# A change to a kernel

A Trainium2 kernel in raw Bass. Each change is traced through the code before it is run; then its result is given, and at the end why.

## The inputs

From the reference program:

~~~python
kernel_name = 'mk_decoder_preln_d1_seqx_r4_de9f5f'
~~~

The reference program's inputs, by name, type and shape:

~~~text
x: float32 [16, 128, 256]
ctx_512: float32 [16, 128, 128]
L0_attn_Wq: float32 [8, 16, 256, 64]
L0_attn_bq: float32 [8, 16, 64]
L0_attn_Wk: float32 [8, 16, 256, 64]
L0_attn_bk: float32 [8, 16, 64]
L0_attn_Wv: float32 [8, 16, 256, 64]
L0_attn_bv: float32 [8, 16, 64]
L0_attn_Wo: float32 [8, 1024, 256]
L0_attn_bo: float32 [8, 256]
L0_attn_ln1_s: float32 [8, 256]
L0_attn_ln1_b: float32 [8, 256]
L0_attn_W1: float32 [8, 256, 1024]
L0_attn_b1: float32 [8, 1024]
L0_attn_W2: float32 [8, 1024, 256]
L0_attn_b2: float32 [8, 256]
L0_attn_ln2_s: float32 [8, 256]
L0_attn_ln2_b: float32 [8, 256]
L0_xattn_Wq: float32 [256, 256]
L0_xattn_bq: float32 [256]
L0_xattn_Wk: float32 [128, 256]
L0_xattn_bk: float32 [256]
L0_xattn_Wv: float32 [128, 256]
L0_xattn_bv: float32 [256]
L0_xattn_Wo: float32 [256, 256]
L0_xattn_bo: float32 [256]
L0_ffn_gate_w: float32 [8, 256]
L0_ffn_shared_gate: float32 [512, 256]
L0_ffn_shared_up: float32 [512, 256]
L0_ffn_shared_down: float32 [256, 512]
L0_ffn_r_gate: float32 [8, 512, 256]
L0_ffn_r_up: float32 [8, 512, 256]
L0_ffn_r_down: float32 [8, 256, 512]
~~~

## The kernel

This version passes the check below. Parts that the changes do not touch are left out, as marked.

~~~python
from contextlib import ExitStack
import concourse.bass as bass
from concourse import mybir
F32 = mybir.dt.float32
F32R = mybir.dt.float32r
U32 = mybir.dt.uint32
I32 = mybir.dt.int32
ALU = mybir.AluOpType
ACT = mybir.ActivationFunctionType
AX = mybir.AxisListType
P = 128
SEQS, SEQ, D = 16, 128, 256
KD = D // P
LAYERS, HEADS, HK, F = 8, 16, 64, 1024
HC = F // P
TS = 4
TOK = TS * SEQ
TILES = SEQS // TS
LAST = LAYERS * TILES
# ... lines 20 to 27 left out
def spread(ap, w):
    return ap.unsqueeze(2).to_broadcast([ap.shape[0], ap.shape[1], w])
# ... lines 30 to 33 left out
def attention_stack(nc, X, ident, x, Wq, bq, Wk, bk, Wv, bv, Wo, bo, s1, c1, W1, b1, W2, b2, s2, c2):
    with ExitStack() as ctx:
        def sb(name, shape, dt=F32):
            return ctx.enter_context(nc.sbuf_tensor(name, shape, dt))
        def sem(name):
            return ctx.enter_context(nc.semaphore(name))
# ... lines 40 to 47 left out
        BNEG = sb("BNEG", [P, 3, HC])
# ... lines 49 to 73 left out
        MV = sb("MV", [P, 2, TS, 2])
        RSTD = sb("RSTD", [P, 2, TS])
# ... lines 76 to 92 left out
        k_mm, v_mm, q_mm, y_mm, yt_mm, x1t_mm, h_mm, z_mm, zt_mm, xt_mm = (
            sem(n) for n in ("k_mm", "v_mm", "q_mm", "y_mm", "yt_mm", "x1t_mm", "h_mm", "z_mm", "zt_mm", "xt_mm"))
# ... lines 95 to 110 left out
        def _(sp):
# ... lines 112 to 134 left out
            def load_ln(dst, scale, bias, layer, done):
                sp.dma_start(dst[:, 0, :], scale[bass.ds(layer, 1), :].to_broadcast([P, D])).then_inc(done, 16)
                sp.dma_start(dst[:, 1, :], bias[bass.ds(layer, 1), :].to_broadcast([P, D])).then_inc(done, 16)
# ... lines 138 to 186 left out
        def _(pool):
            def split_piece(layer, k, first):
# ... lines 189 to 201 left out
                nc.gpsimd.tensor_tensor(hi, src, ONE[:, :].to_broadcast(src.shape), ALU.mult).then_inc(w_hi, 1)
                pool.wait_ge(w_hi, layer * PIECES + (k + 1))
                nc.gpsimd.tensor_tensor(lo, src, hi.bitcast(F32), ALU.subtract).then_inc(w_lo, 1)
            def rstd(out, var, eps, var_sem, var_value, done, value):
                pool.wait_ge(var_sem, var_value)
                nc.gpsimd.tensor_tensor(out, var, eps[:, 0:out.shape[1]], ALU.add).then_inc(done, 1)
# ... lines 208 to 222 left out
            def attend(l, t, c):
# ... lines 224 to 228 left out
                nc.gpsimd.tensor_tensor(r3, r3, spread(CE[:, e, :], SEQ), ALU.mult).then_inc(att_s, 1)
# ... lines 230 to 232 left out
                nc.gpsimd.tensor_tensor(ATT[:, c, :].rearrange("p (b s) -> p b s", b=TS), r3,
                                        spread(CC[:, e, :], SEQ), ALU.add).then_inc(att, 1)
            def slot(l, t, first=False, load=True):
# ... lines 236 to 243 left out
                for c in range(1, HC):
# ... lines 245 to 252 left out
                    if c == HC - 1 and not first:
# ... lines 254 to 260 left out
                        nc.gpsimd.tensor_tensor(rw, rw, bcast(LN2P[:, 0, :], TS), ALU.mult).then_inc(xn_s, 1)
                        pool.wait_ge(xn_s, g)
                        nc.gpsimd.tensor_tensor(X[:, w * TS:(w + 1) * TS, :], rw, bcast(LN2P[:, 1, :], TS),
                                                ALU.add).then_inc(xn, 1)
# ... lines 265 to 283 left out
        def _(pe):
            def split_product(out, whi, wlo, xhi, xlo):
                for kc in range(KD):
                    nc.tensor.matmul(out, whi[:, kc, :], xhi[:, kc, :], start=(kc == 0), stop=False)
                    nc.tensor.matmul(out, whi[:, kc, :], xlo[:, kc, :], start=False, stop=False)
                    ins = nc.tensor.matmul(out, wlo[:, kc, :], xhi[:, kc, :], start=False, stop=(kc == KD - 1))
                return ins
            def project(l, t, c, free):
                g = l * TILES + t
                if c == 0:
                    pe.wait_ge(xt_hi, g + 1)
                    pe.wait_ge(xt_lo, g + 1)
                if t == 0:
                    pe.wait_ge(w_lo, l * PIECES + (c + 1))
                for m, done in enumerate((k_mm, v_mm, q_mm)):
                    for s, value in free[m:m + 1]:
                        pe.wait_ge(s, value)
                    split_product(PS[:, 3 * (c % 2) + m, :], WHI[:, c, m], WLO[:, c, m],
                                  XTHI[:, t % 2], XTLO[:, t % 2]).then_inc(done, 1)
            def after_chunk(n):
                return [(rk, n - 1), (kv_sum, n - 1), (rq, n - 1)]
            def input_fm(j, t):
                pe.wait_ge(xn, j + 1)
                for kc in range(KD):
                    for b in range(TS):
                        ins = nc.tensor.transpose(Yfm[:, kc, b * P:(b + 1) * P],
                                                  X[:, t * TS + b, kc * P:(kc + 1) * P], ident[:, :])
                ins.then_inc(xt_mm, 1)
            def to_tm(done, value, transposed):
                pe.wait_ge(done, value)
                for b in range(TS):
                    for kc in range(KD):
                        ins = nc.tensor.transpose(Ytm[:, b, kc * P:(kc + 1) * P], T[:, kc, b * P:(b + 1) * P],
# ... lines 317 to 335 left out
            def slot(l, t, first=False):
# ... lines 337 to 340 left out
                tile, more, after = exists(l, t), exists(l, t + 1), exists(l, t + 2)
                if more:
                    free = after_chunk(n + 1) if first else [(h_act, n - HC - 1), (h_act, n - HC), (h_act, n - HC - 2)]
                    project(nl, nt, 1, free)
                if tile:
                    inputs = g + 3 if after else LAST
                    pe.wait_ge(xt_hi, inputs)
                    pe.wait_ge(xt_lo, inputs)
# ... lines 349 to 352 left out
                if more:
                    project(nl, nt, 2, after_chunk(n + 2))
                if tile:
                    down(WO, ATT, 1).then_inc(y_mm, 1)
                if more:
                    project(nl, nt, 3, after_chunk(n + 3))
                if tile:
                    to_tm(y_act, g + 1, yt_mm)
                if more:
                    project(nl, nt, 4, after_chunk(n + 4))
# ... lines 363 to 370 left out
                if more:
                    project(nl, nt, 5, after_chunk(n + 5))
                if not first:
                    down(W2S, H, 1).then_inc(z_mm, 1)
                if more:
                    project(nl, nt, 6, after_chunk(n + 6))
                if not first:
                    to_tm(z_act, g, zt_mm)
                if more:
                    project(nl, nt, 7, after_chunk(n + 7))
                if tile:
# ... lines 382 to 384 left out
                    for kc in range(KD):
                        for b in range(TS):
                            ins = nc.tensor.transpose(Yfm[:, kc, b * P:(b + 1) * P],
                                                      R[:, t % 2, b, kc * P:(kc + 1) * P], ident[:, :])
                    ins.then_inc(x1t_mm, 1)
                if after:
                    al, at = slot_of(l, t + 2)
                    project(al, at, 0, after_chunk(n + HC))
# ... lines 393 to 401 left out
            for c in range(HC):
                project(0, 0, c, after_chunk(c) if c >= 2 else [])
# ... lines 404 to 406 left out
            project(0, 1, 0, after_chunk(HC))
            slot(0, 0, first=True)
            with pe.Fori(0, LAYERS - 1, 1) as l:
# ... lines 410 to 414 left out
        def _(act):
            def chunk(l, t, c):
# ... lines 417 to 424 left out
                if not (type(n) is int and n < 2):
                    act.wait_ge(kv_sum, n - 1)
                nc.scalar.activation(EK[:, p, :], PS[:, half, :], ACT.Relu, scale=-1.0,
                                     bias=BNEG[:, 0, c:c + 1]).then_inc(nk, 1)
                nc.scalar.activation(RK[:, p, :], PS[:, half, :], ACT.Relu, bias=BA[:, 0, c:c + 1]).then_inc(rk, 1)
                act.wait_ge(nk, n + 1)
                nc.scalar.activation(EK[:, p, :], EK[:, p, :], ACT.Exp, scale=-1.0).then_inc(ek, 1)
                act.wait_ge(q_mm, n + 1)
                if not (type(n) is int and n < IRING):
                    act.wait_ge(recip, n - (IRING - 1))
                nc.scalar.activation(EQ[:, c % IRING, :], PS[:, half + 2, :], ACT.Relu, scale=-1.0,
                                     bias=BNEG[:, 2, c:c + 1]).then_inc(nq, 1)
                if not (type(n) is int and n < 2):
                    act.wait_ge(denom, n - 1)
                nc.scalar.activation(RQ[:, p, :], PS[:, half + 2, :], ACT.Relu, bias=BA[:, 2, c:c + 1]).then_inc(rq, 1)
                act.wait_ge(nq, n + 1)
                nc.scalar.activation(EQ[:, c % IRING, :], EQ[:, c % IRING, :], ACT.Exp, scale=-1.0).then_inc(eq, 1)
            def invert(l, t, c):
                n, e = (l * TILES + t) * HC + c, c % IRING
                act.wait_ge(denom, n + 1)
                if not (type(n) is int and n < IRING):
# ... lines 446 to 448 left out
                nc.scalar.activation(INV[:, e, :], INV[:, e, :], ACT.Exp, scale=-1.0).then_inc(inv, 1)
            def attention_tables():
                nc.scalar.preload_act_table_set("natural_log_exp_and_others")
            def input_hi(j, t):
                act.wait_ge(xt_mm, j + 1)
                nc.scalar.copy(XTHI[:, t % 2, :, :], Yfm[:, :, :]).then_inc(xt_hi, 1)
            def gelu_down(mm, bias, bias_in, done, l, t, value):
# ... lines 456 to 458 left out
                for m in range(KD):
                    ins = nc.scalar.activation(T[:, m, :], Yfm[:, m, :], ACT.Gelu_apprx_tanh, bias=bias[:, m:m + 1])
                ins.then_inc(done, 1)
            def hidden(l, t, g):
                if t == 0:
                    act.wait_ge(b1_in, (l + 1) * 16)
                for m in range(HC):
                    act.wait_ge(h_mm, g * HC + (m + 1))
                    nc.scalar.activation(H[:, m, :], PS[:, 3 + m % 3, :], ACT.Gelu_apprx_tanh,
                                         bias=B1[:, m:m + 1]).then_inc(h_act, 1)
            def slot(l, t, first=False):
# ... lines 470 to 496 left out
                if tile:
                    act.wait_ge(x1t_mm, g + 1)
                    nc.scalar.copy(X1HI[:, :, :], Yfm[:, :, :]).then_inc(x1_hi, 1)
# ... lines 500 to 522 left out
            with act.Fori(0, LAYERS - 1, 1) as l:
# ... lines 524 to 528 left out
        def _(dve):
            def seq(b):
                return slice(b * SEQ, (b + 1) * SEQ)
            def keys(l, t, c):
# ... lines 533 to 535 left out
                nc.vector.tensor_scalar(EK[:, p, :], EK[:, p, :], -1.0, 1.0, ALU.add, ALU.add).then_inc(k_exp, 1)
                dve.wait_ge(rk, n + 1)
                dve.wait_ge(k_exp, n + 1)
                for b in range(TS):
                    ins = nc.vector.scalar_tensor_tensor(RK[:, p, seq(b)], RK[:, p, seq(b)], 0.0, EK[:, p, seq(b)],
                                                         ALU.add, ALU.add, accum_out=SUMK[:, p, b:b + 1])
                ins.then_inc(k_sum, 1)
                dve.wait_ge(v_mm, n + 1)
# ... lines 544 to 546 left out
                for b in range(TS):
                    ins = nc.vector.scalar_tensor_tensor(EK[:, p, seq(b)], PS[:, half + 1, seq(b)], BA[:, 1, c:c + 1],
                                                         RK[:, p, seq(b)], ALU.add, ALU.mult,
# ... lines 550 to 553 left out
                nc.vector.reciprocal(RSK[:, p, :], SUMK[:, p, :]).then_inc(stat, 1)
                dve.wait_ge(stat, n * 5 + 2)
                nc.vector.tensor_scalar(ES[:, p, :], RSK[:, p, :], EPS_ATT, None, ALU.mult).then_inc(stat, 1)
                dve.wait_ge(kv_sum, n + 1)
                if not (type(n) is int and n < IRING):
                    dve.wait_ge(att, n - (IRING - 1))
                nc.vector.tensor_tensor(CC[:, e, :], KVS[:, p, :], RSK[:, p, :], ALU.mult).then_inc(stat, 1)
                dve.wait_ge(stat, n * 5 + 4)
                nc.vector.tensor_tensor(CE[:, e, :], CC[:, e, :], ES[:, p, :], ALU.mult).then_inc(stat, 1)
            def queries(l, t, c):
# ... lines 564 to 566 left out
                nc.vector.tensor_scalar(EQ[:, e, :], EQ[:, e, :], -1.0, 1.0, ALU.add, ALU.add).then_inc(q_exp, 1)
                if not (type(n) is int and n < 1):
# ... lines 569 to 572 left out
                for b in range(TS):
                    ins = nc.vector.scalar_tensor_tensor(EQ[:, e, seq(b)], EQ[:, e, seq(b)], ES[:, p, b:b + 1],
                                                         RQ[:, p, seq(b)], ALU.add, ALU.add)
                ins.then_inc(denom, 1)
                if not (type(n) is int and n < 1):
                    inverses(n - 1, (c - 1) % HC)
            def residues(n, c):
                e = c % IRING
                dve.wait_ge(inv, n + 1)
                nc.vector.tensor_tensor(EQ[:, e, :], EQ[:, e, :], INV[:, e, :], ALU.mult).then_inc(residue, 1)
            def inverses(n, c):
                e = c % IRING
                dve.wait_ge(residue, n + 1)
                nc.vector.scalar_tensor_tensor(INV[:, e, :], EQ[:, e, :], 2.0, INV[:, e, :], ALU.subtract,
                                               ALU.mult).then_inc(recip, 1)
            def input_lo(j, t):
                dve.wait_ge(xt_hi, j + 1)
                nc.vector.tensor_tensor(XTLO[:, t % 2, :, :], Yfm[:, :, :], XTHI[:, t % 2, :, :].bitcast(F32),
                                        ALU.subtract).then_inc(xt_lo, 1)
            def residual(w, value, mm, add, res):
                dve.wait_ge(mm, value)
                nc.vector.tensor_tensor(R[:, w, :, :], Ytm[:, :, :], add, ALU.add).then_inc(res, 1)
            def statistics(w, value, stats, means, res, i):
# ... lines 596 to 601 left out
                for b in range(TS):
                    ins = nc.vector.bn_aggr(MV[:, i, b, :], ST[:, b, :])
                ins.then_inc(means, 1)
            def normed(w, value, means, rstds, done, i):
                dve.wait_ge(rstds, 2 * value)
                dve.wait_ge(means, value)
                for b in range(TS):
                    ins = nc.vector.tensor_scalar(R[:, w, b, :], R[:, w, b, :], MV[:, i, b, 0:1], RSTD[:, i, b:b + 1],
                                                  ALU.subtract, ALU.mult)
                ins.then_inc(done, 1)
            def slot(l, t, first=False):
# ... lines 613 to 624 left out
                if tile:
                    dve.wait_ge(xn, g + 3)
                    residual(t % 2, g + 1, yt_mm, X[:, tt * TS:(tt + 1) * TS, :], res1)
# ... lines 628 to 631 left out
                if tile:
                    normed(t % 2, g + 1, mv1, r1, n1, 0)
                if more:
                    queries(nl, nt, 4)
                if tile:
# ... lines 637 to 640 left out
                    nc.vector.tensor_tensor(rt, rt, bcast(LN1P[:, 0, :], TS), ALU.mult).then_inc(n1, 1)
                    dve.wait_ge(n1, 2 * g + 2)
                    nc.vector.tensor_tensor(rt, rt, bcast(LN1P[:, 1, :], TS), ALU.add).then_inc(x1, 1)
# ... lines 644 to 653 left out
                if tile:
                    dve.wait_ge(x1_hi, g + 1)
                    nc.vector.tensor_tensor(X1LO[:, :, :], Yfm[:, :, :], X1HI[:, :, :].bitcast(F32),
                                            ALU.subtract).then_inc(x1_lo, 1)
# ... lines 658 to 661 left out
                if not first:
                    normed(w, g, mv2, r2, n2, 1)
# ... lines 664 to 669 left out
            for t in range(TILES):
                if t % 2 == 0:
                    dve.wait_ge(x_in[t // 2], 32)
                for b in range(t * TS, (t + 1) * TS):
                    ins = nc.vector.bn_stats(ST0[:, b, :], X[:, b, :])
# ... lines 675 to 688 left out
            with dve.Fori(0, LAYERS - 1, 1) as l:
# ... lines 690 to 693 left out
XH, XK = 16, 16
CH = P // XK
CTX = 128
def cross_attention(nc, X, ident, x, ctx_in, Wq, bq, Wk, bk, Wv, bv, Wo, bo):
    with ExitStack() as ctx:
        def sb(name, shape, dt=F32):
            return ctx.enter_context(nc.sbuf_tensor(name, shape, dt))
        def sem(name):
            return ctx.enter_context(nc.semaphore(name))
        XIN = sb("XIN", [P, SEQS, D])
        CTXS = sb("CTXS", [P, SEQS, CTX])
        WQ = sb("XWQ", [P, KD, D])
        WK = sb("XWK", [P, D])
        WV = sb("XWV", [P, D])
        WOX = sb("XWO", [P, KD, D])
        BQ = sb("XBQ", [P, KD])
        BK = sb("XBK", [P, KD])
        BV = sb("XBV", [P, D])
        BOX = sb("XBO", [P, D])
        ONES = sb("XONES", [P, 1024])
        MASK = sb("XMASK", [P, CH, SEQ])
        HALF = sb("XHALF", [P, SEQS])
        ST = sb("XST", [P, SEQS, 6])
        MV = sb("XMV", [P, SEQS, 2])
        RSTD = sb("XRSTD", [P, SEQS])
        Z = sb("XZ", [P, 2, D])
        CSEQ = sb("XCSEQ", [P, 2, CTX])
        ZT = sb("XZT", [P, 2, KD, P])
        CT = sb("XCT", [P, 2, P])
        QT = sb("XQT", [P, 2, KD, P])
        KT = sb("XKT", [P, 2, KD, P])
        KX = sb("XKX", [P, 2, CH, SEQ])
        V1 = sb("XV1", [P, 2, XH, XK + 1])
        MX = sb("XMX", [P, 2, CH])
        E = sb("XE", [P, 2, CH, SEQ])
        ET = sb("XET", [P, 2, CH, SEQ])
        RD = sb("XRD", [P, 2, CH])
        O = sb("XO", [P, 2, D])
        OT = sb("XOT", [P, 2, KD, P])
        S = ctx.enter_context(nc.psum_tensor("XS", [P, 2, CH * SEQ], F32))
        PT = ctx.enter_context(nc.psum_tensor("XPT", [P, CH * SEQ], F32))
        A = ctx.enter_context(nc.psum_tensor("XA", [P, 512], F32))
        B = ctx.enter_context(nc.psum_tensor("XB", [P, 512], F32))
        x_in, c_in, w_in, bias_in = (sem(n) for n in ("xx_in", "xc_in", "xw_in", "xbias_in"))
        set0, ones_set, v0, r0, mask_set, kx = (sem(n) for n in ("xset0", "xones_set", "xv0", "xr0", "xmask_set", "xkx"))
        prep, z, mx, sh, rd, o, v1, ob, upd = (
            sem(n) for n in ("xprep", "xz", "xmx", "xsh", "xrd", "xo", "xv1", "xob", "xupd"))
        zct_mm, qk_mm, v_mm, s_mm, pt_mm, pv_mm, ot_mm, p_mm = (
            sem(n) for n in ("xzct_mm", "xqk_mm", "xv_mm", "xs_mm", "xpt_mm", "xpv_mm", "xot_mm", "xp_mm"))
        zct, qt, kt, e, et, ot = (sem(n) for n in ("xzct", "xqt", "xkt", "xe", "xet", "xot"))
        block = ctx.enter_context(nc.Block())
        @block.sync
        def _(sp):
            sp.dma_start(XIN[:, :, :], x.rearrange("b s d -> s b d")).then_inc(x_in, 16)
            sp.dma_start(CTXS[:, :, :], ctx_in.rearrange("b s d -> s b d")).then_inc(c_in, 16)
            sp.dma_start(WQ[:, :, :], Wq.rearrange("(c p) n -> p c n", p=P)).then_inc(w_in, 16)
            sp.dma_start(WK[:, :], Wk).then_inc(w_in, 16)
            sp.dma_start(WV[:, :], Wv).then_inc(w_in, 16)
            sp.dma_start(WOX[:, :, :], Wo.rearrange("(c p) n -> p c n", p=P)).then_inc(w_in, 16)
            sp.dma_start(BQ[:, :], bq.rearrange("(c p) -> p c", p=P), allow_slow_non_contiguous=True).then_inc(bias_in, 16)
            sp.dma_start(BK[:, :], bk.rearrange("(c p) -> p c", p=P), allow_slow_non_contiguous=True).then_inc(bias_in, 16)
            sp.dma_start(BV[:, :], bv.unsqueeze(0).to_broadcast([P, D])).then_inc(bias_in, 16)
            sp.dma_start(BOX[:, :], bo.unsqueeze(0).to_broadcast([P, D])).then_inc(bias_in, 16)
        @block.gpsimd
        def _(pool):
            nc.gpsimd.memset(HALF[:, :], -0.5).then_inc(set0, 1)
            nc.gpsimd.memset(MASK[:, :, :], 1.0).then_inc(set0, 1)
            nc.gpsimd.memset(V1[:, :, :, XK:XK + 1], 1.0).then_inc(ones_set, 1)
            pool.wait_ge(set0, 2)
            nc.gpsimd.affine_select(out=MASK[:, :, :], in_=MASK[:, :, :], compare_op=ALU.is_ge, fill=0.0, base=0,
                                    pattern=[[-XK, CH], [0, SEQ]], channel_multiplier=1).then_inc(mask_set, 1)
            pool.wait_ge(mask_set, 1)
            nc.gpsimd.affine_select(out=MASK[:, :, :], in_=MASK[:, :, :], compare_op=ALU.is_ge, fill=0.0, base=XK - 1,
                                    pattern=[[XK, CH], [0, SEQ]], channel_multiplier=-1).then_inc(mask_set, 1)
            pool.wait_ge(prep, 3)
            nc.gpsimd.tensor_scalar(RSTD[:, :], MV[:, :, 1], 1e-5, None, ALU.add).then_inc(v0, 1)
# ... lines 770 to 776 stand in the diff
                    pool.wait_ge(s_mm, u - 1)
# ... lines 778 to 894 stand in the diff
            for b in range(SEQS):
                ins = nc.vector.bn_stats(ST[:, b, :], X[:, b, :])
            ins.then_inc(prep, 1)
            dve.wait_ge(prep, 2)
            for b in range(SEQS):
                ins = nc.vector.bn_aggr(MV[:, b, :], ST[:, b, :])
            ins.then_inc(prep, 1)
            dve.wait_ge(r0, 1)
# ... lines 903 to 938 stand in the diff
EA = E + 1
RT = SEQS + E
UNITS = SEQS + RT
ROWS = UNITS * P
def mixture(nc, X, ident, out, gate_w, shared, routed):
    rows_in = nc.dram_tensor("rows_in", (ROWS, D), F32, kind="Internal").ap()
    rows_out = nc.dram_tensor("rows_out", (ROWS, D), F32, kind="Internal").ap()
    with ExitStack() as ctx:
        def sb(name, shape, dt=F32):
            return ctx.enter_context(nc.sbuf_tensor(name, shape, dt))
        WGU = sb("WGU", [P, EA, 2, KD, FF])
        WD = sb("WD", [P, EA, FC, D])
        EID = sb("EID", [P, UNITS], I32)
        ROW = sb("ROW", [P, SEQS], U32)
        PSX = ctx.enter_context(nc.psum_tensor("PSX", [P, 8, 512], F32))
        route(nc, X, ident, gate_w, shared, routed, rows_in, WGU, WD, EID, ROW, PSX)
        experts(nc, ident, rows_in, rows_out, WGU, WD, EID, PSX)
        combine(nc, X, rows_out, ROW, out)
def route(nc, X, ident, gate_w, shared, routed, rows_in, WGU, WD, EID, ROW, PSX):
    with ExitStack() as ctx:
        def sb(name, shape, dt=F32):
            return ctx.enter_context(nc.sbuf_tensor(name, shape, dt))
        def sem(name):
            return ctx.enter_context(nc.semaphore(name))
        RAW = sb("RAW", [P, 3, 1024])
        ZERO = sb("ZERO", [P, D])
        ZN = sb("ZN", [P, SEQS, D])
        XS = sb("XSC", [P, SEQS, D])
        ZG = sb("ZG", [P, 2, KD, TOK])
        GW = sb("GW", [E, D])
        GT = sb("GT", [P, KD, E])
        ST = sb("RST", [P, SEQS, 6])
        MV = sb("RMV", [P, SEQS, 2])
        RSTD = sb("RRSTD", [P, SEQS])
        HALF = sb("RHALF", [P, SEQS])
        BEFORE = sb("BEFORE", [P, P])
        ONES = sb("RONES", [P, P])
        IOTE = sb("IOTE", [P, SEQS, E])
        IOT128 = sb("IOT128", [P, E, SEQS])
        IOTU = sb("IOTU", [P, RT, E])
        LG = sb("LG", [P, SEQS, E])
        MXL = sb("MXL", [P, SEQS])
        SC = sb("SC", [P, SEQS])
        PICK = sb("PICK", [P, SEQS, E])
        IDX = sb("IDX", [P, SEQS])
        OH = sb("OH", [P, SEQS, E])
        TOTS = sb("TOTS", [P, SEQS, E])
        BASE = sb("BASE", [P, SEQS + 1, E])
        MORE = sb("MORE", [P, E, SEQS])
        NT = sb("NT", [P, E])
        START = sb("START", [P, E + 1])
        PAST = sb("PAST", [P, RT, E])
        EIDF = sb("EIDF", [P, RT])
        RB = sb("RB", [P, E])
        POS = sb("POS", [P, SEQS, E])
        POSF = sb("POSF", [P, SEQS])
        raw_in = [sem(f"raw_in{i}") for i in range(3)]
        gw_in, zeroed, zn_out, scattered = (sem(n) for n in ("gw_in", "zeroed", "zn_out", "scattered"))
        consts, zero_set, before_set, v0, r0 = (sem(n) for n in ("rconsts", "zero_set", "before_set", "rv0", "rr0"))
        gt_mm, zt_mm, lg_mm, pre_mm = (sem(n) for n in ("gt_mm", "rzt_mm", "lg_mm", "pre_mm"))
# ... lines 999 to 1001 left out
        prep, zn, step, xs, oh, row, mxl = (sem(n) for n in ("rprep", "rzn", "rstep", "rxs", "roh", "rrow", "rmxl"))
        block = ctx.enter_context(nc.Block())
        @block.sync
        def _(sp):
            def load(k, mats):
                for i, w in enumerate(mats):
                    if not (type(k) is int and k == 0):
# ... lines 1009 to 1018 left out
            with sp.Fori(0, E, 1) as e:
# ... lines 1020 to 1023 left out
        def _(pool):
# ... lines 1025 to 1041 left out
            nc.gpsimd.tensor_scalar(RSTD[:, :], MV[:, :, 1], 1e-5, None, ALU.add).then_inc(v0, 1)
            pool.wait_ge(v0, 1)
            nc.gpsimd.tensor_tensor(RSTD[:, :], RSTD[:, :], HALF[:, :], ALU.pow).then_inc(r0, 1)
# ... lines 1045 to 1047 left out
            for b in range(SEQS):
                pool.indirect_dma_start(out=rows_in[:, :], out_offset=bass.IndirectOffsetOnAxis(ROW[:, b:b + 1], 0),
# ... lines 1050 to 1054 left out
        def _(pe):
            def matrix(k, i):
                oc, icn = (KD, FC) if i < 2 else (FC, KD)
                pe.wait_ge(raw_in[i], 16 * k + 16)
                if not (type(k) is int and k == 0):
# ... lines 1060 to 1067 left out
            for kc in range(KD):
                ins = nc.tensor.transpose(PSX[:, 7, kc * E:(kc + 1) * E], GW[:, kc * P:(kc + 1) * P], ident[0:E, 0:E])
            ins.then_inc(gt_mm, 1)
            for q in range(TILES):
# ... lines 1072 to 1074 left out
                for kc in range(KD):
                    for b in range(TS):
                        ins = nc.tensor.transpose(PSX[:, 2 * (q % 2) + kc, b * P:(b + 1) * P],
                                                  ZN[:, q * TS + b, kc * P:(kc + 1) * P], ident[:, :])
# ... lines 1079 to 1082 left out
                for b in range(TS):
                    s = q * TS + b
                    for kc in range(KD):
                        ins = nc.tensor.matmul(PSX[:, 6, s * E:(s + 1) * E], ZG[:, q % 2, kc, b * P:(b + 1) * P],
                                               GT[:, kc, :], start=(kc == 0), stop=(kc == KD - 1))
# ... lines 1088 to 1095 left out
            with pe.Fori(1, EA, 1) as k:
# ... lines 1097 to 1099 left out
        def _(act):
            def matrix(k, place, i):
# ... lines 1102 to 1105 left out
                nc.scalar.copy(dst, src).then_inc(w_sb[i], 1)
            act.wait_ge(gt_mm, 1)
            nc.scalar.copy(GT[:, :, :], PSX[:, 7, 0:KD * E].rearrange("p (c e) -> p c e", c=KD)).then_inc(gt, 1)
            for q in range(TILES):
                act.wait_ge(zt_mm, q + 1)
                nc.scalar.copy(ZG[:, q % 2, :, :], PSX[:, 2 * (q % 2):2 * (q % 2) + 2, :]).then_inc(zg, 1)
# ... lines 1112 to 1115 left out
            with act.Fori(0, E, 1) as e:
# ... lines 1117 to 1119 left out
        def _(dve):
            for b in range(SEQS):
                ins = nc.vector.bn_stats(ST[:, b, :], X[:, b, :])
            ins.then_inc(prep, 1)
            dve.wait_ge(prep, 1)
            for b in range(SEQS):
                ins = nc.vector.bn_aggr(MV[:, b, :], ST[:, b, :])
# ... lines 1127 to 1129 left out
            for q in range(TILES):
                for b in range(q * TS, (q + 1) * TS):
                    ins = nc.vector.tensor_scalar(ZN[:, b, :], X[:, b, :], MV[:, b, 0:1], RSTD[:, b:b + 1], ALU.subtract,
                                                  ALU.mult)
                ins.then_inc(zn, 1)
            steps = [0]
            def then(ins):
                steps[0] += 1
                ins.then_inc(step, 1)
                dve.wait_ge(step, steps[0])
# ... lines 1140 to 1142 left out
            nc.vector.tensor_reduce(MXL[:, :], LG[:, :, :], AX.X, ALU.max).then_inc(mxl, 1)
            dve.wait_ge(mxl, 1)
            then(nc.vector.tensor_tensor(PICK[:, :, :], LG[:, :, :], spread(MXL[:, :], E), ALU.is_lt))
            then(nc.vector.scalar_tensor_tensor(PICK[:, :, :], PICK[:, :, :], float(E), IOTE[:, :, :], ALU.mult, ALU.add))
            then(nc.vector.tensor_reduce(IDX[:, :], PICK[:, :, :], AX.X, ALU.min))
            nc.vector.tensor_tensor(OH[:, :, :], IOTE[:, :, :], spread(IDX[:, :], E), ALU.is_equal).then_inc(oh, 1)
            dve.wait_ge(sc, 1)
            dve.wait_ge(zn, TILES)
            for b in range(SEQS):
                ins = nc.vector.tensor_scalar(XS[:, b, :], ZN[:, b, :], SC[:, b:b + 1], None, ALU.mult)
# ... lines 1153 to 1155 left out
            for b in range(SEQS):
                then(nc.vector.tensor_tensor(BASE[:, b + 1, :], BASE[:, b, :], TOTS[:, b, :], ALU.add))
            then(nc.vector.tensor_tensor(MORE[:, :, :], spread(BASE[:, SEQS, :], SEQS), IOT128[:, :, :], ALU.is_gt))
            then(nc.vector.tensor_reduce(NT[:, :], MORE[:, :, :], AX.X, ALU.add))
            for e in range(E):
                then(nc.vector.tensor_tensor(START[:, e + 1:e + 2], START[:, e:e + 1], NT[:, e:e + 1], ALU.add))
            then(nc.vector.tensor_tensor(PAST[:, :, :], bcast(START[:, 1:E + 1], RT), IOTU[:, :, :], ALU.is_le))
            then(nc.vector.tensor_reduce(EIDF[:, :], PAST[:, :, :], AX.X, ALU.add))
            then(nc.vector.tensor_scalar(EID[:, SEQS:UNITS], EIDF[:, :], float(E - 1), None, ALU.min))
            then(nc.vector.tensor_scalar(RB[:, :], START[:, 0:E], float(P), float(SEQS * P), ALU.mult, ALU.add))
            then(nc.vector.tensor_tensor(POS[:, :, :], BASE[:, 0:SEQS, :], bcast(RB[:, :], SEQS), ALU.add))
            then(nc.vector.tensor_tensor(POS[:, :, :], POS[:, :, :], PSX[:, 7, 0:P].rearrange("p (b e) -> p b e", e=E),
                                         ALU.add))
            dve.wait_ge(oh, 1)
            then(nc.vector.tensor_tensor(POS[:, :, :], POS[:, :, :], OH[:, :, :], ALU.mult))
            then(nc.vector.tensor_reduce(POSF[:, :], POS[:, :, :], AX.X, ALU.add))
            nc.vector.tensor_copy(ROW[:, :], POSF[:, :]).then_inc(row, 1)
def experts(nc, ident, rows_in, rows_out, WGU, WD, EID, PSX):
    with ExitStack() as ctx:
        def sb(name, shape, dt=F32):
            return ctx.enter_context(nc.sbuf_tensor(name, shape, dt))
        def sem(name):
            return ctx.enter_context(nc.semaphore(name))
        XU = sb("XU", [P, 2, D])
# ... lines 1180 to 1183 left out
        OU = sb("OU", [P, 2, D])
# ... lines 1185 to 1191 left out
        def _(sp):
            def load(i, j):
                u = 2 * i + j
                if not (type(i) is int and i == 0):
                    sp.wait_ge(xt_mm, u - 1)
                sp.dma_start(XU[:, j, :], rows_in[bass.ds(u * P, P), :]).then_inc(xu_in[j], 16)
            for j in range(2):
                load(0, j)
            with sp.Fori(1, HALVES, 1) as i:
# ... lines 1201 to 1203 left out
        def _(pool):
            with pool.Fori(0, HALVES, 1) as i:
                for j in range(2):
                    u = 2 * i + j
                    pool.wait_ge(ou, u + 1)
                    pool.dma_start(rows_out[bass.ds(u * P, P), :], OU[:, j, :]).then_inc(stored[j], 16)
# ... lines 1210 to 1212 left out
        def _(pe):
            def turn_input(i, j):
                u = 2 * i + j
                pe.wait_ge(xu_in[j], 16 * i + 16)
                if not (type(i) is int and u == 0):
                    pe.wait_ge(xt, u)
                for kc in range(KD):
                    ins = nc.tensor.transpose(PSX[:, 6, kc * P:(kc + 1) * P], XU[:, j, kc * P:(kc + 1) * P], ident[:, :])
                ins.then_inc(xt_mm, 1)
            def gate_up(i, j):
                u = 2 * i + j
                e = nc.tensor.value_load(EID[0:1, bass.ds(u, 1)], min_val=0, max_val=E)
                pe.wait_ge(xt, u + 1)
                for m, done in enumerate((g_mm, u_mm)):
                    if not (type(i) is int and i == 0):
                        pe.wait_ge((sg, ac)[m], u - 1)
                    for kc in range(KD):
                        ins = nc.tensor.matmul(PSX[:, 2 * m + j, :], XTU[:, j, kc, :], WGU[:, e, m, kc, :],
                                               start=(kc == 0), stop=(kc == KD - 1))
                    ins.then_inc(done, 1)
            def turn_hidden(i, j):
                u = 2 * i + j
                pe.wait_ge(ac, u + 1)
                if not (type(i) is int and u == 0):
# ... lines 1237 to 1240 left out
            def down(i, j):
                u = 2 * i + j
                e = nc.tensor.value_load(EID[0:1, bass.ds(u, 1)], min_val=0, max_val=E)
                pe.wait_ge(at, u + 1)
                if not (type(i) is int and i == 0):
                    pe.wait_ge(ou, u - 1)
                for c in range(FC):
                    ins = nc.tensor.matmul(PSX[:, 5 + 2 * j, 0:D], AT[:, j, c, :], WD[:, e, c, :], start=(c == 0),
# ... lines 1249 to 1265 left out
            with pe.Fori(1, HALVES - 1, 1) as i:
# ... lines 1267 to 1269 left out
        def _(act):
            def evac_input(i, j):
                act.wait_ge(xt_mm, 2 * i + (j + 1))
                nc.scalar.copy(XTU[:, j, :, :], PSX[:, 6, 0:D].rearrange("p (c t) -> p c t", c=KD)).then_inc(xt, 1)
# ... lines 1274 to 1277 left out
            def evac_hidden(i, j):
                act.wait_ge(at_mm, 2 * i + (j + 1))
                nc.scalar.copy(AT[:, j, :, :], PSX[:, 4, :].rearrange("p (c t) -> p c t", c=FC)).then_inc(at, 1)
# ... lines 1281 to 1292 left out
            with act.Fori(0, HALVES - 1, 1) as i:
# ... lines 1294 to 1296 left out
        def _(dve):
            def product(i, j):
# ... lines 1299 to 1301 left out
                nc.vector.tensor_tensor(AC[:, j, :], SG[:, j, :], PSX[:, 2 + j, :], ALU.mult).then_inc(ac, 1)
            def result(i, j, first):
# ... lines 1304 to 1307 left out
                nc.vector.tensor_copy(OU[:, j, :], PSX[:, 5 + 2 * j, 0:D]).then_inc(ou, 1)
# ... lines 1309 to 1316 left out
            with dve.Fori(1, HALVES - 1, 1) as i:
                pair(i, False, True)
            pair(HALVES - 1, False, False)
def combine(nc, X, rows_out, ROW, out):
    with ExitStack() as ctx:
        def sem(name):
            return ctx.enter_context(nc.semaphore(name))
        SH = ctx.enter_context(nc.sbuf_tensor("SH", [P, SEQS, D], F32))
        RO = ctx.enter_context(nc.sbuf_tensor("RO", [P, SEQS, D], F32))
# ... lines 1326 to 1330 left out
        def _(sp):
            sp.dma_start(SH[:, :, :], rows_out[0:SEQS * P, :].rearrange("(b p) d -> p b d", p=P)).then_inc(sh_in, 16)
            for t in range(TILES):
                sp.wait_ge(ready, t + 1)
                sp.dma_start(out[t * TS:(t + 1) * TS, :, :].rearrange("b s d -> s b d"),
                             X[:, t * TS:(t + 1) * TS, :]).then_inc(written, 16)
            sp.wait_ge(written, 16 * TILES)
        @block.gpsimd
        def _(pool):
            for b in range(SEQS):
                pool.indirect_dma_start(out=RO[:, b, :], out_offset=None, in_=rows_out[:, :],
                                        in_offset=bass.IndirectOffsetOnAxis(ROW[:, b:b + 1], 0)
                                        ).then_inc(ro_in[b // (SEQS // 2)], 16)
        @block.vector
        def _(dve):
            dve.wait_ge(sh_in, 16)
            nc.vector.tensor_tensor(X[:, :, :], X[:, :, :], SH[:, :, :], ALU.add).then_inc(added, 1)
            dve.wait_ge(added, 1)
            for t in range(TILES):
                bs = slice(t * TS, (t + 1) * TS)
                dve.wait_ge(ro_in[t // 2], 16 * SEQS // 2)
                nc.vector.tensor_tensor(X[:, bs, :], X[:, bs, :], RO[:, bs, :], ALU.add).then_inc(ready, 1)
def decoder(nc, a, out):
    with ExitStack() as ctx:
        X = ctx.enter_context(nc.sbuf_tensor("X", [P, SEQS, D], F32))
        ident = ctx.enter_context(nc.sbuf_tensor("ident", [P, P], F32))
        ident_set = ctx.enter_context(nc.semaphore("ident_set"))
# ... lines 1358 to 1365 left out
        attention_stack(nc, X, ident, a["x"], *(a["L0_attn_" + n] for n in (
            "Wq", "bq", "Wk", "bk", "Wv", "bv", "Wo", "bo", "ln1_s", "ln1_b", "W1", "b1", "W2", "b2", "ln2_s", "ln2_b")))
        cross_attention(nc, X, ident, a["x"], a["ctx_512"], *(a["L0_xattn_" + n] for n in (
            "Wq", "bq", "Wk", "bk", "Wv", "bv", "Wo", "bo")))
        mixture(nc, X, ident, out, a["L0_ffn_gate_w"], [a["L0_ffn_shared_" + n] for n in ("gate", "up", "down")],
                [a["L0_ffn_r_" + n] for n in ("gate", "up", "down")])
def kernel(**inputs):
# ... lines 1373 to 1376 left out
    arrays = {name: np.ascontiguousarray(a) for name, a in inputs.items()}
    aps = {name: nc.dram_tensor(name, a.shape, mybir.dt.from_np(a.dtype), kind="ExternalInput").ap()
           for name, a in arrays.items()}
    out = nc.dram_tensor("out", (SEQS, SEQ, D), F32, kind="ExternalOutput").ap()
    decoder(nc, aps, out)
    return run_bass_kernel_spmd(nc, [arrays], core_ids=[0]).results[0]["out"]
~~~

## The check

Each version is built for the chip and then run in the instruction-level simulator with its race detector on. The run must end, and the outputs must be finite and agree with the reference within bounds. A version can fail by a data race, a semaphore race, a deadlock, NaN or inf, wrong values, a read of memory that it has not written, or a refusal by the build. The simulator fills memory that was never written with NaN and refuses most reads of bytes that still belong to an earlier tile.

## Change 1, to the kernel above

~~~diff
--- before.py
+++ after.py
@@ -770,7 +770,7 @@
             pool.wait_ge(v0, 1)
             nc.gpsimd.tensor_tensor(RSTD[:, :], RSTD[:, :], HALF[:, :], ALU.pow).then_inc(r0, 1)
             pool.wait_ge(mask_set, 2)
-            def unit(i, j, c):
+            def apart(i, j, c):
                 u = (2 * i + j) * KD + c
                 pool.wait_ge(kt, 2 * i + (j + 1))
                 if not (type(i) is int and u < 2):
@@ -778,117 +778,209 @@
                 nc.gpsimd.tensor_tensor(KX[:, c, :, :], bcast(KT[:, j, c, :], CH), MASK[:, :, :], ALU.mult).then_inc(kx, 1)
             for j in range(2):
                 for c in range(KD):
-                    unit(0, j, c)
+                    apart(0, j, c)
             with pool.Fori(1, SEQS // 2, 1) as i:
                 for j in range(2):
                     for c in range(KD):
-                        unit(i, j, c)
+                        apart(i, j, c)
+        def step(i, j):
+            b = 2 * i + j
+            known = type(i) is int
+            return b, not (known and b == 0), not (known and b >= SEQS - 1), not (known and b >= SEQS - 2)
+        def steps(engine, run):
+            for j in range(2):
+                run(0, j)
+            with engine.Fori(1, SEQS // 2 - 1, 1) as i:
+                for j in range(2):
+                    run(i, j)
+            for j in range(2):
+                run(SEQS // 2 - 1, j)
         @block.tensor
         def _(pe):
-            def prepare(i, j):
-                b = 2 * i + j
+            def turn_inputs(b, j):
                 pe.wait_ge(z, b + 1)
-                if not (type(i) is int and b == 0):
+                if not (type(b) is int and b == 0):
                     pe.wait_ge(v1, b)
                 for kc in range(KD):
                     nc.tensor.transpose(A[:, kc * P:(kc + 1) * P], Z[:, j, kc * P:(kc + 1) * P], ident[:, :])
                 nc.tensor.transpose(A[:, 2 * P:3 * P], CSEQ[:, j, :], ident[:, :]).then_inc(zct_mm, 1)
+            def make_qk(b, j):
                 pe.wait_ge(zct, b + 1)
-                for c in range(KD):
-                    for kc in range(KD):
-                        nc.tensor.matmul(A[:, c * P:(c + 1) * P], WQ[:, kc, c * P:(c + 1) * P], ZT[:, j, kc, :],
-                                         start=(kc == 0), stop=(kc == KD - 1))
                 for c in range(KD):
                     ins = nc.tensor.matmul(A[:, (2 + c) * P:(3 + c) * P], WK[:, c * P:(c + 1) * P], CT[:, j, :],
                                            start=True, stop=True)
+                for c in range(KD):
+                    for kc in range(KD):
+                        ins = nc.tensor.matmul(A[:, c * P:(c + 1) * P], WQ[:, kc, c * P:(c + 1) * P], ZT[:, j, kc, :],
+                                               start=(kc == 0), stop=(kc == KD - 1))
                 ins.then_inc(qk_mm, 1)
+            def make_v(b, j):
                 pe.wait_ge(qt, b + 1)
                 pe.wait_ge(kt, b + 1)
                 nc.tensor.matmul(A[:, 0:D], CT[:, j, :], WV[:, :], start=True, stop=True).then_inc(v_mm, 1)
-            def scores(i, j, c):
-                u = (2 * i + j) * KD + c
+            def scores(b, j, c):
+                u = b * KD + c
                 pe.wait_ge(kx, u + 1)
-                if not (type(i) is int and u < 2):
+                if not (type(b) is int and u < 2):
                     pe.wait_ge(sh, u - 1)
                 for hf in range(2):
                     ins = nc.tensor.matmul(S[:, c, hf * 512:(hf + 1) * 512], QT[:, j, c, :],
                                            KX[:, c, hf * 4:(hf + 1) * 4, :].rearrange("p h s -> p (h s)"),
                                            start=True, stop=True)
                 ins.then_inc(s_mm, 1)
-            def weigh(i, j, c):
-                u = (2 * i + j) * KD + c
+            def turn_weights(b, j, c):
+                u = b * KD + c
                 pe.wait_ge(e, u + 1)
-                if not (type(i) is int and u < 1):
+                if not (type(b) is int and u < 1):
                     pe.wait_ge(et, u)
                 for h in range(CH):
                     ins = nc.tensor.transpose(PT[:, h * SEQ:(h + 1) * SEQ], E[:, c, h, :], ident[:, :])
                 ins.then_inc(pt_mm, 1)
+            def weigh(b, j, c):
+                u = b * KD + c
                 pe.wait_ge(et, u + 1)
-                pe.wait_ge(v1, 2 * i + (j + 1))
-                if not (type(i) is int and u < 1):
+                pe.wait_ge(v1, b + 1)
+                if not (type(b) is int and u < 1):
                     pe.wait_ge(o, u)
                 for h in range(CH):
                     ins = nc.tensor.matmul(B[:, h * (XK + 1):(h + 1) * (XK + 1)], ET[:, c, h, :], V1[:, j, c * CH + h, :],
                                            start=True, stop=True)
                 ins.then_inc(pv_mm, 1)
-            def project(i, j):
-                b = 2 * i + j
+            def turn_output(b, j, known_first):
                 pe.wait_ge(o, (b + 1) * KD)
+                if not known_first:
+                    pe.wait_ge(upd, b)
                 for kc in range(KD):
                     ins = nc.tensor.transpose(B[:, 256 + kc * P:256 + (kc + 1) * P], O[:, j, kc * P:(kc + 1) * P],
                                               ident[:, :])
                 ins.then_inc(ot_mm, 1)
+            def project(b, j):
                 pe.wait_ge(ot, b + 1)
                 for kc in range(KD):
                     ins = nc.tensor.matmul(B[:, 256:512], OT[:, j, kc, :], WOX[:, kc, :], start=(kc == 0),
                                            stop=(kc == KD - 1))
                 ins.then_inc(p_mm, 1)
-                pe.wait_ge(upd, b + 1)
-            def seq_steps(i, j):
-                prepare(i, j)
-                for c in range(KD):
-                    scores(i, j, c)
-                for c in range(KD):
-                    weigh(i, j, c)
-                project(i, j)
+            def run(i, j):
+                b, before, after, after2 = step(i, j)
+                k = 1 - j
+                scores(b, j, 1)
+                turn_weights(b, j, 0)
+                if after:
+                    make_qk(b + 1, k)
+                weigh(b, j, 0)
+                if before:
+                    turn_output(b - 1, k, type(b) is int and b == 1)
+                if after:
+                    make_v(b + 1, k)
+                turn_weights(b, j, 1)
+                if before:
+                    project(b - 1, k)
+                if after:
+                    scores(b + 1, k, 0)
+                weigh(b, j, 1)
+                if after2:
+                    turn_inputs(b + 2, j)
             pe.wait_ge(w_in, 64)
             pe.wait_ge(ones_set, 1)
-            for j in range(2):
-                seq_steps(0, j)
-            with pe.Fori(1, SEQS // 2, 1) as i:
-                for j in range(2):
-                    seq_steps(i, j)
+            turn_inputs(0, 0)
+            make_qk(0, 0)
+            make_v(0, 0)
+            turn_inputs(1, 1)
+            scores(0, 0, 0)
+            steps(pe, run)
+            turn_output(SEQS - 1, 1, False)
+            project(SEQS - 1, 1)
         @block.scalar
         def _(act):
-            def seq_steps(i, j):
-                b = 2 * i + j
+            def inputs(b, j):
                 act.wait_ge(zct_mm, b + 1)
                 nc.scalar.copy(ZT[:, j, :, :], A[:, 0:2 * P].rearrange("p (c t) -> p c t", c=KD))
                 nc.scalar.copy(CT[:, j, :], A[:, 2 * P:3 * P]).then_inc(zct, 1)
+            def qk(b, j):
                 act.wait_ge(qk_mm, b + 1)
-                for c in range(KD):
-                    ins = nc.scalar.activation(QT[:, j, c, :], A[:, c * P:(c + 1) * P], ACT.Identity, bias=BQ[:, c:c + 1])
-                ins.then_inc(qt, 1)
                 for c in range(KD):
                     ins = nc.scalar.activation(KT[:, j, c, :], A[:, (2 + c) * P:(3 + c) * P], ACT.Identity,
                                                bias=BK[:, c:c + 1])
                 ins.then_inc(kt, 1)
                 for c in range(KD):
-                    u = b * KD + c
-                    act.wait_ge(sh, u + 1)
-                    nc.scalar.activation(E[:, c, :, :], E[:, c, :, :], ACT.Exp, scale=XK ** -0.5).then_inc(e, 1)
-                for c in range(KD):
-                    u = b * KD + c
-                    act.wait_ge(pt_mm, u + 1)
-                    nc.scalar.copy(ET[:, c, :, :], PT[:, :].rearrange("p (h s) -> p h s", h=CH)).then_inc(et, 1)
+                    ins = nc.scalar.activation(QT[:, j, c, :], A[:, c * P:(c + 1) * P], ACT.Identity, bias=BQ[:, c:c + 1])
+                ins.then_inc(qt, 1)
+            def weights(b, c):
+                act.wait_ge(sh, b * KD + (c + 1))
+                nc.scalar.activation(E[:, c, :, :], E[:, c, :, :], ACT.Exp, scale=XK ** -0.5).then_inc(e, 1)
+            def turned_weights(b, c):
+                act.wait_ge(pt_mm, b * KD + (c + 1))
+                nc.scalar.copy(ET[:, c, :, :], PT[:, :].rearrange("p (h s) -> p h s", h=CH)).then_inc(et, 1)
+            def turned_output(b, j):
                 act.wait_ge(ot_mm, b + 1)
                 nc.scalar.copy(OT[:, j, :, :], B[:, 256:512].rearrange("p (c t) -> p c t", c=KD)).then_inc(ot, 1)
+            def run(i, j):
+                b, before, after, after2 = step(i, j)
+                k = 1 - j
+                turned_weights(b, 0)
+                if after:
+                    qk(b + 1, k)
+                weights(b, 1)
+                if before:
+                    turned_output(b - 1, k)
+                turned_weights(b, 1)
+                if after:
+                    weights(b + 1, 0)
+                if after2:
+                    inputs(b + 2, j)
             act.wait_ge(bias_in, 64)
-            with act.Fori(0, SEQS // 2, 1) as i:
-                for j in range(2):
-                    seq_steps(i, j)
+            inputs(0, 0)
+            qk(0, 0)
+            inputs(1, 1)
+            weights(0, 0)
+            steps(act, run)
+            turned_output(SEQS - 1, 1)
         @block.vector
         def _(dve):
+            def normed(b, j):
+                if not (type(b) is int and b < 2):
+                    dve.wait_ge(zct_mm, b - 1)
+                nc.vector.tensor_copy(CSEQ[:, j, :], CTXS[:, b, :])
+                nc.vector.tensor_scalar(Z[:, j, :], X[:, b, :], MV[:, b, 0:1], RSTD[:, bass.ds(b, 1)], ALU.subtract,
+                                        ALU.mult).then_inc(z, 1)
+            def values(b, j):
+                dve.wait_ge(v_mm, b + 1)
+                nc.vector.tensor_tensor(V1[:, j, :, 0:XK], A[:, 0:D].rearrange("p (h k) -> p h k", h=XH),
+                                        BV[:, :].rearrange("p (h k) -> p h k", h=XH), ALU.add).then_inc(v1, 1)
+            def shifted(b, c):
+                u = b * KD + c
+                dve.wait_ge(s_mm, u + 1)
+                scores = S[:, c, :].rearrange("p (h s) -> p h s", h=CH)
+                nc.vector.tensor_reduce(MX[:, c, :], scores, AX.X, ALU.max).then_inc(mx, 1)
+                dve.wait_ge(mx, u + 1)
+                nc.vector.tensor_tensor(E[:, c, :, :], scores, spread(MX[:, c, :], SEQ), ALU.subtract).then_inc(sh, 1)
+            def output(b, j, c):
+                u = b * KD + c
+                dve.wait_ge(pv_mm, u + 1)
+                out = B[:, 0:CH * (XK + 1)].rearrange("p (h k) -> p h k", h=CH)
+                nc.vector.reciprocal(RD[:, c, :], out[:, :, XK]).then_inc(rd, 1)
+                dve.wait_ge(rd, u + 1)
+                nc.vector.tensor_tensor(O[:, j, c * P:(c + 1) * P].rearrange("p (h k) -> p h k", h=CH),
+                                        out[:, :, 0:XK], spread(RD[:, c, :], XK), ALU.mult).then_inc(o, 1)
+            def update(b):
+                dve.wait_ge(p_mm, b + 1)
+                dve.wait_ge(ob, b + 1)
+                nc.vector.tensor_tensor(X[:, b, :], X[:, b, :], B[:, 256:512], ALU.add).then_inc(upd, 1)
+            def run(i, j):
+                b, before, after, after2 = step(i, j)
+                k = 1 - j
+                nc.vector.tensor_tensor(X[:, b, :], X[:, b, :], BOX[:, :], ALU.add).then_inc(ob, 1)
+                shifted(b, 1)
+                output(b, j, 0)
+                if after:
+                    values(b + 1, k)
+                if after2:
+                    normed(b + 2, j)
+                if before:
+                    update(b - 1)
+                if after:
+                    shifted(b + 1, 0)
+                output(b, j, 1)
             dve.wait_ge(x_in, 16)
             nc.vector.tensor_tensor(X[:, :, :], X[:, :, :], XIN[:, :, :], ALU.add).then_inc(prep, 1)
             dve.wait_ge(prep, 1)
@@ -903,36 +995,12 @@
             dve.wait_ge(prep, 3)
             dve.wait_ge(bias_in, 64)
             dve.wait_ge(c_in, 16)
-            def seq_steps(i, j):
-                b = 2 * i + j
-                nc.vector.tensor_copy(CSEQ[:, j, :], CTXS[:, b, :])
-                nc.vector.tensor_scalar(Z[:, j, :], X[:, b, :], MV[:, b, 0:1], RSTD[:, bass.ds(b, 1)], ALU.subtract,
-                                        ALU.mult).then_inc(z, 1)
-                dve.wait_ge(v_mm, b + 1)
-                nc.vector.tensor_tensor(V1[:, j, :, 0:XK], A[:, 0:D].rearrange("p (h k) -> p h k", h=XH),
-                                        BV[:, :].rearrange("p (h k) -> p h k", h=XH), ALU.add).then_inc(v1, 1)
-                for c in range(KD):
-                    u = b * KD + c
-                    dve.wait_ge(s_mm, u + 1)
-                    scores = S[:, c, :].rearrange("p (h s) -> p h s", h=CH)
-                    nc.vector.tensor_reduce(MX[:, c, :], scores, AX.X, ALU.max).then_inc(mx, 1)
-                    dve.wait_ge(mx, u + 1)
-                    nc.vector.tensor_tensor(E[:, c, :, :], scores, spread(MX[:, c, :], SEQ), ALU.subtract).then_inc(sh, 1)
-                for c in range(KD):
-                    u = b * KD + c
-                    dve.wait_ge(pv_mm, u + 1)
-                    out = B[:, 0:CH * (XK + 1)].rearrange("p (h k) -> p h k", h=CH)
-                    nc.vector.reciprocal(RD[:, c, :], out[:, :, XK]).then_inc(rd, 1)
-                    dve.wait_ge(rd, u + 1)
-                    nc.vector.tensor_tensor(O[:, j, c * P:(c + 1) * P].rearrange("p (h k) -> p h k", h=CH),
-                                            out[:, :, 0:XK], spread(RD[:, c, :], XK), ALU.mult).then_inc(o, 1)
-                nc.vector.tensor_tensor(X[:, b, :], X[:, b, :], BOX[:, :], ALU.add).then_inc(ob, 1)
-                dve.wait_ge(p_mm, b + 1)
-                dve.wait_ge(ob, b + 1)
-                nc.vector.tensor_tensor(X[:, b, :], X[:, b, :], B[:, 256:512], ALU.add).then_inc(upd, 1)
-            with dve.Fori(0, SEQS // 2, 1) as i:
-                for j in range(2):
-                    seq_steps(i, j)
+            normed(0, 0)
+            normed(1, 1)
+            values(0, 0)
+            shifted(0, 0)
+            steps(dve, run)
+            update(SEQS - 1)
 E, FF = 8, 512
 FC = FF // P
 SHARED = E
~~~

### Trace

1. The hunks in order.
 - Pool: `unit` becomes `apart`, with the same body and loops. It touches KX, KT, MASK, kt, s_mm, kx.
 - New helpers `step` and `steps`: flags before/after/after2, trips 0 and 1 unrolled, Fori 1..6 over i, trips 14 and 15 unrolled.
 - PE: the sequence-at-a-time body becomes a pipeline over sequences b-1, b, b+1, b+2. It touches PSUM A (one bank), B (one bank), S (four), PT (two). The trailing `pe.wait_ge(upd, b + 1)` is gone; `pe.wait_ge(upd, b)` appears in `turn_output`. K products come before Q products.
 - ACT: the same copies and activations, in pipeline order, KT before QT.
 - DVE: `normed` gains `zct_mm, b - 1`; `update` is delayed by one sequence. It touches CSEQ, Z, V1, MX, E, RD, O, X.
 - The old DVE loop is removed and a prologue and epilogue are added.

2. Trip ranges. `steps` runs b=0,1, then i=1..6 gives b=2..13, then b=14,15. `after` is false only at 15, `after2` at 14 and 15, `before` only at 0. In the Fori b is an expression and `known` is false, so all three flags are true; b+2 reaches 15 at most. The prologue makes inputs 0 and 1, qk 0, v 0 and scores (0,0). The epilogue does output 15. Every sequence is handled once on each engine, so the counts match.

3. Does the new order deadlock? PE at b=1 runs scores(1,1), turn_weights(1,0), make_qk(2), weigh(1,0), turn_output(0), make_v(2), turn_weights(1,1), project(0), scores(2,0), weigh(1,1), turn_inputs(3).
 - ACT runs turned_weights(1,0), qk(2), weights(1,1), turned_output(0), turned_weights(1,1), weights(2,0), inputs(3).
 - DVE runs shifted(1,1), output(1,0), values(2), normed(3), update(0), shifted(2,0), output(1,1).
 - scores(2,0) has u=4, waiting kx 5 and sh 3; sh 3 came from shifted(1,0) in the preceding trip. kx 5 needs kt 3 from qk(2) and s_mm 3. weigh(1,1) waits o 3, from output(1,0). turn_inputs(3) waits z 4 and v1 3, both earlier on DVE. update(0) waits p_mm 1, from project(0), whose ot 1 comes from ACT after ot_mm 1.
 - No wait points forward. Trip 15 drops the b+1 parts on all three engines together. No cycle.

4. Bank A. Could PE overwrite A while ACT or DVE reads it? turn_inputs(b+2) waits `v1, b` with value b+2, so values(b+1) has finished reading. make_qk waits zct, which the second input copy raises. make_v waits both qt and kt, so the KT and QT reads are over. All A users form a chain; this closes. The new `normed` wait of zct_mm b+1 for normed(b+2) protects Z and CSEQ slot j, last transposed for sequence b.

5. SBUF double buffers at b=2.
 - QT[1] is written by qk(3) after qk_mm 4, later on PE than scores(1,*); the Trainium skill states that matmuls complete in program order.
 - KT[1]: kx 4, which scores(1,1) awaited, covers Pool's last read.
 - V1[1]: values(3) waits v_mm 4, later than weigh(1,1).
 - ET[1]: turned_weights(2,1) waits pt_mm 6, later than weigh(1,1).
 - O[0]: output(2,0) waits pv_mm 5, later than turn_output(0), which ran in trip 1.
 - E[0]: shifted(3,0) waits s_mm 7, later than turn_weights(2,0).
 - OT alternates, and its earlier project precedes the next ot_mm for that slot.
 All close.

6. X. update(b-1) reads X[b-1] after `ob` reached b, raised one trip earlier; normed(b+2) reads a row not yet touched by `ob`. RD and MX have their own waits. This closes.

7. S and PT. S[:,0] and S[:,1] are two banks each, so scores(b+1,0) beside a DVE read of S[:,1] meets different banks; its own half waits sh 2b+1. PT is guarded by et u. These close.

8. Bank B. `B` is [P, 512] fp32, 2048 bytes, exactly one bank over all four quadrants. Columns 0:136 hold the weighted values, 256:512 hold the turned output and the projection. In the removed code, project waited `o, (b + 1) * KD` for its own sequence before touching B, and PE ended each sequence on `upd`. Does the new order keep one engine in the bank at a time?
 Trip b=1:
 - weigh(1,0), u=2, waits et 3, v1 2, o 2, writes B[0:136] and raises pv_mm to 3.
 - DVE's `dve.wait_ge(pv_mm, u + 1)` opens at 3; reciprocal reads `out[:, :, XK]` from B, then tensor_tensor reads B[0:136] and raises o to 3.
 - PE's next item is turn_output(0,0,True). It waits `o, (b + 1) * KD` = 2, already met before weigh(1,0), and skips `upd` because known_first is true.
 - Its two transposes therefore write B[256:512] right behind weigh. Nothing waits o 3 before them.
 DVE reads bank B while PE writes bank B, in the same quadrants and disjoint columns.

9. Could another wait separate them? PE's next wait for o 3 is in weigh(1,1), after both turn_output(0) and project(0). At a middle trip, b=4, turn_output(3) waits o 8 and upd 3: o 8 is output(3,1), upd 3 is update(2), both older than output(4,0). So output(4,0) is unordered against turn_output(3) on every trip from 1 to 15. The Trainium skill's PSUM page says that such pairs raise a collision even at disjoint columns, that the hardware does not arbitrate, and that guarding must go by bank and quadrant.

10. Further places in B.
 - turned_output(b-1) on ACT reads B[256:512] after ot_mm, with no wait on o 2b+1, beside DVE's output(b,0).
 - update(b-1) on DVE opens at p_mm b and reads B[256:512]. PE then goes through scores(b+1,0) to weigh(b,1), which waits et 2b+2 and o 2b+1 but not upd b. At b=1 that wait is o 3 while upd 1 may be pending, so the PE write can meet the update read.
 By bytes alone the columns are disjoint, and `upd` guards 256:512 correctly, so values would agree if only bytes counted.

11. Accumulation flags. project's two matmuls into B[256:512] are adjacent on PE, so no other `start=True` clears the bank's bits between them. make_qk completes each column group before starting the next. No wrong sum there.

12. Weighing. Deadlock, byte hazards, counts and indices all close. What stays open is bank B, first at b=1: weigh(1,0) releases DVE and PE's very next transposes go to the same bank, with both waits already satisfied or skipped. The overlap repeats every trip. The forecast is a PSUM bank conflict reported as a data race; a pass remains possible only if the detector compares bytes rather than banks.

Verdict before the run: it fails with a data race (chance of passing: 22 in 100).

### Result

The version failed with a data race.

~~~text
PsumBankConflict: PSUM bank conflict (core 0): DVE READ(XB) and the earlier PE WRITE(XB) both use PSUM bank 7, partitions 0-31, and nothing orders them: the earlier instruction is PE instruction #8279 and engine DVE is only synchronized with PE instructions through #8277.
Prior Instruction I-8947 :  PE Matmult out=[dt.float32@XB_set+384:[[512, 128], [1, 128]]] in=[dt.float32@ident_set:[[128, 128], [1, 128]], dt.float32@XO_set+128:[[512, 128], [1, 128]]] start_tensor_calc=True stop_tensor_calc=True is_transpose=True tile_size=(128, 128) tile_position=(0, 0)  update:S[xot_mm]++1
Current Instruction I-9518 : DVE Reciprocal wait:S[xpv_mm]>=3 out=[dt.float32@XRD_set:[[16, 128], [1, 8]]] in=[dt.float32@XB_set+16:[[512, 128], [17, 8]]]  update:S[xrd]++1
~~~

## Trying a fix

Steps 8 to 10 found it: DVE's Reciprocal waits xpv_mm>=3, raised by weigh(1,0), and is synchronized with PE only through #8277, while transpose #8279 writes XB+384 in bank 7. A repair must also order `weigh(b,1)` and `update(b-1)`, the second place in step 10.

~~~diff
--- before.py
+++ after.py
@@ -870,4 +870,5 @@
                 weigh(b, j, 0)
                 if before:
+                    pe.wait_ge(o, b * KD + 1)
                     turn_output(b - 1, k, type(b) is int and b == 1)
                 if after:
@@ -878,4 +879,6 @@
                 if after:
                     scores(b + 1, k, 0)
+                if before:
+                    pe.wait_ge(upd, b)
                 weigh(b, j, 1)
                 if after2:
~~~

PE now waits for output(b,0) before the transposes, so ACT's later read is ordered too; update(b-1) ends before weigh(b,1). Existing o and ot waits order the other uses of B. Both awaited DVE items depend only on PE work already issued, so no cycle appears, and no count changes. The remaining risk is a hazard elsewhere in the pipeline that this conflict hid; the chains through A, S and PT appear closed. Chance of passing: 88 in 100.

The patched version passed the check.

The run confirms that the two waits together pass; neither was run alone, and the patched version was not run on a chip. The patch cures the fault by real order. It gives up the overlap of `turn_output(b - 1, ...)` with `output(b,0)` and of `weigh(b, j, 1)` with `update(b - 1)`, which one shared bank does not allow. The older `o` and `upd` waits inside `turn_output` are now redundant, except `o` in the epilogue.

## Why change 1 failed

The deciding rule comes from the message and the Trainium skill's page "PSUM — Partial Sum Buffer": order two engines by bank and quadrant, not by column. In the kernel before the change, `project` waited for its own sequence's `o`, the latest read by DVE of that bank, and PE ended each sequence on `pe.wait_ge(upd, b + 1)`.

That page reports a TensorE write against a VectorE read as a measured hardware error with wrong reads, disjoint columns included. On hardware the same error would be expected whenever the accesses overlap in time (not run).

The trace in hindsight. Step 8 decided it: it names the transposes behind `weigh(1,0)` and the reciprocal that they meet. Step 9 holds as well.

Step 12's doubt, whether the detector compares bytes or banks, is settled: banks.

Step 10's further conflicts (ACT's `turned_output` beside `output(b,0)`, and `weigh(b,1)` beside `update(b-1)`) were not reached by the failing run. The patched version has neither: `ot_mm` now follows `o` at 2b+1, and `upd` at b precedes `weigh(b,1)`.

To carry over. When a serial kernel is pipelined and two results share one PSUM bank, check that each PE write is ordered against every DVE or ACT access to the same bank and quadrants, whichever columns that access touches. A wait that only covers the operand can be too old: here `turn_output(b - 1, ...)` waited for `o` at 2b, while `output(b,0)` was still to read the bank.
